# Re-balancing the last blocks of the attention and expert pipeline: four score banks, a split attention-output copy, and late roundings moved to the Vector engine

A Trainium2 kernel in raw Bass, reviewed for correctness before it was run.

## The reference

~~~python
import numpy as np
import jax
import jax.numpy as jnp
def _softmax(x, axis=-1):
    return jax.nn.softmax(x, axis=axis)
def _gelu(x):
    return jax.nn.gelu(x, approximate=True)
def _silu(x):
    return jax.nn.silu(x)
def _sigmoid(x):
    return jax.nn.sigmoid(x)
def _layernorm(x, axis=-1, eps=1e-05):
    m = jnp.mean(x, axis=axis, keepdims=True)
    v = jnp.var(x, axis=axis, keepdims=True)
    return (x - m) / jnp.sqrt(v + eps)
def _scatter_add(tgt, idx, src, axis=0):
    return tgt.at[idx].add(src)
def _segment_sum(src, seg, n):
    return jax.ops.segment_sum(src, seg, n)
kernel_name = 'mk_prb_d1_jaxref_r8_edf36e'
def setup_inputs(seed: int=0):
    np.random.seed(seed)
    _w = jnp.asarray
    def _L0_attn_setup():
        import jax, jax.numpy as jnp
        import numpy as np
        import math
        NUM_HEADS = 16
        def rotate_half(x):
            x1 = x[..., ::2]
            x2 = x[..., 1::2]
            return jnp.concatenate([-x2, x1], axis=-1)
        def rope_sin_cos(T, D):
            inv_freq = 1.0 / 10000.0 ** (jnp.arange(0, D, 2, dtype=jnp.float32) / D)
            pos = jnp.arange(T, dtype=jnp.float32)
            freqs = pos[:, None] * inv_freq[None, :]
            emb = jnp.concatenate([freqs, freqs], axis=-1)
            return (jnp.sin(emb)[None, None, :, :], jnp.cos(emb)[None, None, :, :])
        key = jax.random.key(seed)
        k1, k2, k3, k4, k5 = jax.random.split(key, 5)
        B, T, C = (2, 256, 128)
        s = 1.0 / math.sqrt(C)
        return {'x': jax.random.normal(k1, (B, T, C), dtype=jnp.float32), 'Wqkv': jax.random.normal(k2, (C, 3 * C), dtype=jnp.float32) * s, 'bqkv': jnp.zeros((3 * C,), dtype=jnp.float32), 'Wout': jax.random.normal(k3, (C, C), dtype=jnp.float32) * s, 'bout': jnp.zeros((C,), dtype=jnp.float32)}
    _L0_attn_in = _L0_attn_setup()
    def _L0_ffn_setup():
        import jax, jax.numpy as jnp
        import numpy as np
        B, S, D = (2, 256, 128)
        I = 64
        E = 16
        TOP_K = 2
        def _mlp(x, wg, wu, wd):
            return jnp.einsum('bsi,id->bsd', jax.nn.silu(x @ wg) * (x @ wu), wd)
        key = jax.random.key(seed)
        ks = jax.random.split(key, 10)
        sc_d = 1.0 / np.sqrt(D)
        sc_i = 1.0 / np.sqrt(I)
        return {'x': jax.random.normal(ks[0], (B, S, D), dtype=jnp.float32), 'gate_w': jax.random.normal(ks[1], (D, E), dtype=jnp.float32) * sc_d, 'gate_b': jnp.zeros((E,), dtype=jnp.float32), 'shared_wg': jax.random.normal(ks[2], (D, I), dtype=jnp.float32) * sc_d, 'shared_wu': jax.random.normal(ks[3], (D, I), dtype=jnp.float32) * sc_d, 'shared_wd': jax.random.normal(ks[4], (I, D), dtype=jnp.float32) * sc_i, 'experts_wg': jax.random.normal(ks[5], (E, D, I), dtype=jnp.float32) * sc_d, 'experts_wu': jax.random.normal(ks[6], (E, D, I), dtype=jnp.float32) * sc_d, 'experts_wd': jax.random.normal(ks[7], (E, I, D), dtype=jnp.float32) * sc_i}
    _L0_ffn_in = _L0_ffn_setup()
    _d = {'L0_attn_x': _L0_attn_in['x'], 'L0_attn_Wqkv': _L0_attn_in['Wqkv'], 'L0_attn_bqkv': _L0_attn_in['bqkv'], 'L0_attn_Wout': _L0_attn_in['Wout'], 'L0_attn_bout': _L0_attn_in['bout'], 'L0_ffn_gate_w': _L0_ffn_in['gate_w'], 'L0_ffn_gate_b': _L0_ffn_in['gate_b'], 'L0_ffn_shared_wg': _L0_ffn_in['shared_wg'], 'L0_ffn_shared_wu': _L0_ffn_in['shared_wu'], 'L0_ffn_shared_wd': _L0_ffn_in['shared_wd'], 'L0_ffn_experts_wg': _L0_ffn_in['experts_wg'], 'L0_ffn_experts_wu': _L0_ffn_in['experts_wu'], 'L0_ffn_experts_wd': _L0_ffn_in['experts_wd']}
    _x0 = _d['L0_attn_x']
    _d['L0_attn_x'] = jax.random.normal(jax.random.fold_in(jax.random.key(seed), 1), (8, 256, 128), dtype=_x0.dtype)
    del _x0
    return _d
def reference(L0_attn_x, L0_attn_Wqkv, L0_attn_bqkv, L0_attn_Wout, L0_attn_bout, L0_ffn_gate_w, L0_ffn_gate_b, L0_ffn_shared_wg, L0_ffn_shared_wu, L0_ffn_shared_wd, L0_ffn_experts_wg, L0_ffn_experts_wu, L0_ffn_experts_wd):
    def _L0_attn_ref(x, Wqkv, bqkv, Wout, bout):
        import jax, jax.numpy as jnp
        import numpy as np
        import math
        NUM_HEADS = 16
        def rotate_half(x):
            x1 = x[..., ::2]
            x2 = x[..., 1::2]
            return jnp.concatenate([-x2, x1], axis=-1)
        def rope_sin_cos(T, D):
            inv_freq = 1.0 / 10000.0 ** (jnp.arange(0, D, 2, dtype=jnp.float32) / D)
            pos = jnp.arange(T, dtype=jnp.float32)
            freqs = pos[:, None] * inv_freq[None, :]
            emb = jnp.concatenate([freqs, freqs], axis=-1)
            return (jnp.sin(emb)[None, None, :, :], jnp.cos(emb)[None, None, :, :])
        B, T, C = x.shape
        H = NUM_HEADS
        D = C // H
        qkv = x @ Wqkv + bqkv
        qkv = qkv.reshape(B, T, 3, H, D).transpose(2, 0, 3, 1, 4)
        q, k, v = (qkv[0], qkv[1], qkv[2])
        sin, cos = rope_sin_cos(T, D)
        q = q * cos + rotate_half(q) * sin
        k = k * cos + rotate_half(k) * sin
        scores = jnp.einsum('bhtd,bhsd->bhts', q, k) / math.sqrt(D)
        probs = jax.nn.softmax(scores, axis=-1)
        attn = jnp.einsum('bhts,bhsd->bhtd', probs, v)
        attn = attn.transpose(0, 2, 1, 3).reshape(B, T, C)
        return attn @ Wout + bout
    def _L0_ffn_ref(x, gate_w, gate_b, shared_wg, shared_wu, shared_wd, experts_wg, experts_wu, experts_wd):
        import jax, jax.numpy as jnp
        import numpy as np
        B, S, D = (2, 256, 128)
        I = 64
        E = 16
        TOP_K = 2
        def _mlp(x, wg, wu, wd):
            return jnp.einsum('bsi,id->bsd', jax.nn.silu(x @ wg) * (x @ wu), wd)
        router_logits = jax.nn.sigmoid(x @ gate_w + gate_b)
        expert_values, expert_indices = jax.lax.top_k(router_logits, k=TOP_K)
        expert_values = expert_values / jnp.sum(expert_values, axis=-1, keepdims=True)
        hg = jnp.einsum('bsd,edi->bsei', x, experts_wg)
        hu = jnp.einsum('bsd,edi->bsei', x, experts_wu)
        all_outputs = jnp.einsum('bsei,eid->bsed', jax.nn.silu(hg) * hu, experts_wd)
        selected = jnp.take_along_axis(all_outputs, expert_indices[..., None], axis=2)
        expert_weighted = jnp.sum(expert_values[..., None] * selected, axis=2)
        return x + _mlp(x, shared_wg, shared_wu, shared_wd) + expert_weighted
    x = L0_attn_x
    xn = _layernorm(x, axis=-1)
    x = x + _L0_attn_ref(xn, L0_attn_Wqkv, L0_attn_bqkv, L0_attn_Wout, L0_attn_bout) + _L0_ffn_ref(xn, L0_ffn_gate_w, L0_ffn_gate_b, L0_ffn_shared_wg, L0_ffn_shared_wu, L0_ffn_shared_wd, L0_ffn_experts_wg, L0_ffn_experts_wu, L0_ffn_experts_wd)
    return x
_drawn_inputs = setup_inputs
def setup_inputs(seed=0):
    import zlib
    import numpy as np
    out = dict(_drawn_inputs(seed))
    spreads = {'L0_attn_bqkv': (0.0, 0.1), 'L0_attn_bout': (0.0, 0.1), 'L0_ffn_gate_b': (0.0, 0.1)}
    factors = {}
    for name, (base, spread) in spreads.items():
        noise = np.random.default_rng([zlib.crc32(name.encode()), seed]).standard_normal(out[name].shape)
        drawn = base * np.exp(spread * noise) if base else spread * noise
        out[name] = jnp.asarray(drawn.astype(out[name].dtype))
    for name, factor in factors.items():
        out[name] = (out[name] * factor).astype(out[name].dtype)
    return out
~~~

## The kernel before

This version passed the check below.

Parts that the change does not touch are left out, as marked.

~~~python
import numpy as np
import concourse.bass as bass
from concourse import mybir
from contextlib import ExitStack
B, T, C, H, D = 8, 256, 128, 16, 8
E, I, TOPK = 16, 64, 2
P = 128
GB = 2
G = B // GB
GT = GB * T
NTB = GT // P
SB = T // P
NQ = 4
QB = H // NQ
NBLK = B * QB
LEAD = 4
NCH = E // 2 + 1
NCHUNKS = G * NCH
PRODUCTS = ((0, 0), (1, 0), (2, 0), (0, 1), (1, 1), (0, 2))
RUNS = (((0, 3, 0), (3, 2, 0), (5, 1, 0)), ((0, 3, 0), (3, 2, 1), (5, 1, 2)))
WRITES = sum(len(runs) for runs in RUNS)
TERMS = len(PRODUCTS)
PARTS = 3
KROWS = TERMS * D
MROW = 2 * KROWS
MROWS = 2 * PARTS
KALL = MROW + MROWS
SCALE = float(D) ** -0.5
EPS = 1e-5
CHLEAD = 6
ROUTE_STAGES = 7
SPLIT_STAGES = 5
PART_STAGES = (1, 3, 4)
FIRST, LAST = -CHLEAD, NBLK + 1
LATE_A = {
# ... lines 36 to 40 left out
    "G4a": {0: -5, 1: -1, 2: 8, 3: 16},
}
EARLY_B = {
    "G4b": {1: -4, 2: 4, 3: 12},
    "G2b": {1: -3, 2: 5, 3: 13},
    "G3b": {1: -1, 2: 8, 3: 16},
    "G5": {0: -6, 1: -2, 2: 7, 3: 15},
    "G6": {0: -5, 1: 2, 2: 9, 3: 17},
    "T2": {0: 6, 1: 10, 2: 14, 3: 18, 4: 22, 5: 26, 6: 30, 7: 33},
    "O2": {0: 11, 1: 19, 2: 27, 3: 32},
}
SPLIT_BLOCK = {
    (0, 0, 1): -6, (0, 1, 1): -5,
    (1, 0, 0): -2, (1, 0, 1): -1, (1, 1, 0): 0, (1, 1, 1): 2,
    (2, 0, 0): 6, (2, 0, 1): 7, (2, 1, 0): 9, (2, 1, 1): 10,
    (3, 0, 0): 14, (3, 0, 1): 16, (3, 1, 0): 17, (3, 1, 1): 18,
}
NORMALISE_BLOCK = {2: 3, 3: 10}
RESIDUAL_BLOCK = (1, 8, 22, 23)
SCRATCH_BLOCK = {2: 0, 3: 3, 4: 8, 5: 11, 6: 17, 7: 20}
ROUTE_AHEAD = 1
ROUTE_FIRST = (0, 0, 3, 3, 3, 3, 3)
ROUTE_START = (4, 1, 1)
def late_a(blk):
    return [(kind, of) for kind, blocks in LATE_A.items() for of, at in blocks.items() if at == blk]
def early_b(blk):
    return [(kind, of) for kind, blocks in EARLY_B.items() for of, at in blocks.items() if at == blk]
def negated_half(blk):
    return blk // 2 + 1 if blk % 2 == 0 and blk // 2 + 1 in range(2 * B) else None
def transposed_half(blk):
    return negated_half(blk - 1)
# ... lines 72 to 98 left out
def layer_kernel(nc, x, wqk, wv, bias, wout, gate_w, gate_b, swg, swu, swd, ewg, ewu, ewd,
                 cos, sin, ident, identb, iota, kones, out):
    f32, f32r, bf16, u32 = mybir.dt.float32, mybir.dt.float32r, mybir.dt.bfloat16, mybir.dt.uint32
    ALU = mybir.AluOpType
    ACT = mybir.ActivationFunctionType
    AX = mybir.AxisListType
    A_USE, B_USE, S_USE = bank_uses()
    q_dram = nc.dram_tensor("q_parts", [B, 4, NQ, KROWS, T], bf16).ap()
    k_dram = nc.dram_tensor("k_parts", [B, 4, NQ, KROWS, T], bf16).ap()
    w_dram = nc.dram_tensor("route_w", [G, E, GT], f32).ap()
    ctx = ExitStack()
    with ctx:
        def sb(name, shape, dt=f32):
            return ctx.enter_context(nc.sbuf_tensor(name, shape, dt))
        def ps(name):
            return ctx.enter_context(nc.psum_tensor(name, [P, 512], f32))
        def sem(name):
            return ctx.enter_context(nc.semaphore(name))
# ... lines 117 to 172 left out
        PV, FA, FB, Y = ps("PV"), ps("FA"), ps("FB"), ps("Y")
# ... lines 174 to 179 left out
        up_hi_ready, up_split, down_hi_ready, down_split = sem("up_hi_ready"), sem("up_split"), sem("down_hi_ready"), sem("down_split")
        xhi_ready, xlo_ready = sem("xhi_ready"), sem("xlo_ready")
        rope_added, rest_ready = sem("rope_added"), sem("rest_ready")
        parts_done = [sem("parts_done0"), sem("parts_done1")]
        scratch_done = [sem("scratch_done0"), sem("scratch_done1")]
        hat_ld = [sem(f"hat_ld{i}") for i in range(4)]
        max_ld = [sem(f"max_ld{i}") for i in range(4)]
        md_ready = sem("md_ready")
        s1_ready, s1_read, s2_ready, exp_done = sem("s1_ready"), sem("s1_read"), sem("s2_ready"), sem("exp_done")
        pv_done, pv_copied = sem("pv_done"), sem("pv_copied")
        fa_ready, fa_read, fb_ready, fb_read = sem("fa_ready"), sem("fa_read"), sem("fb_ready"), sem("fb_read")
        th_ready, gu_weighted, hid_hi_ready, hid_ready = sem("th_ready"), sem("gu_weighted"), sem("hid_hi_ready"), sem("hid_ready")
        down_done, y_copied, o_ready, out_done = sem("down_done"), sem("y_copied"), sem("o_ready"), sem("out_done")
        wtok_ready, wd_done, wbc_ld = sem("wtok_ready"), sem("wd_done"), [sem(f"wbc_ld{c}") for c in range(E // 2)]
        dve_step, pool_step = sem("dve_step"), sem("pool_step")
        block = ctx.enter_context(nc.Block())
        def chunk_group(n):
            return n // NCH, n % NCH
        def chunk_cols(c):
            return (0, I) if c == 0 else (I + (c - 1) * P, I + c * P)
        def split_stage(engine, queue, stage, w, g, slot):
            cols = slice(slot * T, (slot + 1) * T)
            whole, left, part = rope[:, w, 0, cols], rest[:, w, cols], [parts[:, w, k, cols] for k in range(PARTS)]
            if stage == 0:
                return engine.tensor_tensor(whole, whole, rope[:, w, 1, cols], ALU.add)
            if stage == 1:
# ... lines 206 to 214 left out
        def _(sp):
            sp.dma_start(x_sb[:, 0], x[0]).then_inc(ld_x[0], 16)
            sp.dma_start(ident_sb[:], ident).then_inc(ld_id, 16)
            sp.dma_start(x_sb[:, 1], x[1]).then_inc(ld_x[1], 16)
            sp.dma_start(bias_sb[:], bias).then_inc(ld_bias, 16)
# ... lines 220 to 263 left out
            def load_max(h):
                sp.wait_ge(s1_read, S_USE["M", h] + 1)
                if h >= 4:
                    sp.wait_ge(s2_ready, 2 * NQ * (h - 3))
# ... lines 268 to 270 left out
            def load_route(g, c):
# ... lines 272 to 275 left out
                if g >= 2:
                    sp.wait_ge(gu_weighted, NCH * (g - 2) + c + 2)
                for e2 in range(2):
                    sp.dma_start(wbc[I * e2:I * (e2 + 1), g % 2, c],
                                 w_dram[g, 2 * c + e2].unsqueeze(0).broadcast_to([I, GT])).then_inc(wbc_ld[c], 16)
            scratch(0)
            load_hats(0)
# ... lines 283 to 304 left out
            sp.wait_ge(o_ready, G)
            sp.dma_start(out[G - 1][:, 0:SB, :], last[:, 0:SB, :]).then_inc(out_done, 16)
            sp.wait_ge(fa_read, A_USE["O1", B - 1] + 1)
            sp.dma_start(out[G - 1][:, SB:, :], last[:, SB:, :]).then_inc(out_done, 16)
            sp.wait_ge(out_done, 16 * (G + 1))
        @block.tensor
        def _(pe):
            def split_product(bank, w_hi, w_lo, m_hi, m_lo, start=True, stop=True):
                nc.tensor.matmul(bank, w_hi, m_hi, start=start, stop=False)
                nc.tensor.matmul(bank, w_lo, m_hi, start=False, stop=False)
                return nc.tensor.matmul(bank, w_hi, m_lo, start=False, stop=stop)
            def take_a(key):
                if A_USE[key]:
                    pe.wait_ge(fa_read, A_USE[key])
            def take_b(key):
                if B_USE[key]:
                    pe.wait_ge(fb_read, B_USE[key])
            def take_s(key):
                if S_USE[key] >= 2:
                    pe.wait_ge(s1_read, S_USE[key] - 1)
                return S1[S_USE[key] % 2]
            def fill_a(kind, g):
                gp = g % 2
                if kind == "G1":
                    take_a((kind, g))
                    for t in range(NTB):
# ... lines 331 to 333 left out
                        last = nc.tensor.transpose(FA[:, t * P:(t + 1) * P], xn[:, gp, t, :], ident_sb[:])
                    last.then_inc(fa_ready, 1)
                elif kind in ("G2a", "G3a"):
                    w = 0 if kind == "G2a" else 2
                    pe.wait_ge(wqk_split, 1)
                    pe.wait_ge(xlo_ready, g + 1)
                    take_a((kind, g))
                    split_product(FA[:], wqk_hi[:, w, :], wqk_lo[:, w, :], xT_hi[:, gp], xT_lo[:, gp]).then_inc(fa_ready, 1)
                elif kind == "G4a":
                    if g == 0:
                        pe.wait_ge(ld_wv, 16)
                    take_a((kind, g))
                    for t in range(NTB):
                        last = nc.tensor.matmul(FA[:, t * P:(t + 1) * P], xT[:, gp, t * P:(t + 1) * P], wv_sb[:],
                                                start=True, stop=True)
                    last.then_inc(fa_ready, 1)
                elif kind == "T1":
                    pe.wait_ge(pv_copied, g + 1)
                    take_a((kind, g))
                    for t in range(SB):
                        for hg in range(2):
                            at = (2 * t + hg) * P
                            last = nc.tensor.transpose(FA[:, at:at + P], pv_sb[:, hg, t * P:(t + 1) * P], ident_sb[:])
                    last.then_inc(fa_ready, 1)
                elif kind == "O1":
                    pe.wait_ge(fb_read, B_USE["T2", g] + 1)
                    if g == 1:
                        pe.wait_ge(ld_wout, 16)
                    take_a((kind, g))
                    for t in range(*projected_tiles(g)):
                        last = nc.tensor.matmul(FA[:, t * P:(t + 1) * P], attnT[:, t * P:(t + 1) * P], wout_sb[:],
                                                start=True, stop=True)
                    last.then_inc(fa_ready, 1)
            def fill_b(kind, g):
                gp = g % 2
                if kind in ("G2b", "G3b"):
                    w = 1 if kind == "G2b" else 3
                    take_b((kind, g))
                    split_product(FB[:], wqk_hi[:, w, :], wqk_lo[:, w, :], xT_hi[:, gp], xT_lo[:, gp]).then_inc(fb_ready, 1)
                elif kind == "G4b":
                    if g == 0:
                        pe.wait_ge(ld_gate, 16 * (1 + NTB))
                    pe.wait_ge(fa_read, A_USE["G1", g] + 1)
                    take_b((kind, g))
                    for t in range(NTB):
                        last = nc.tensor.matmul(FB[32 * t:32 * t + 32, 0:P], gatew_sb[:], xT[:, gp, t * P:(t + 1) * P],
                                                start=True, stop=True)
                    last.then_inc(fb_ready, 1)
                elif kind == "G5":
                    take_b((kind, g))
                    pe.wait_ge(fb_read, B_USE["G4b", g] + 1)
                    nc.tensor.transpose(FB[:, 0:P], logitT[:], ident_sb[:]).then_inc(fb_ready, 1)
                elif kind == "G6":
                    pe.wait_ge(wtok_ready, g + 1)
                    take_b((kind, g))
                    nc.tensor.transpose(FB[0:NTB * E, 0:P], wtok[:].rearrange("p t e -> p (t e)"),
                                        ident_sb[:]).then_inc(fb_ready, 1)
                elif kind == "T2":
                    pe.wait_ge(fa_read, A_USE["T1", g] + 1)
                    take_b((kind, g))
                    for t in range(SB):
                        last = nc.tensor.transpose(FB[:, t * P:(t + 1) * P], attn[:, t, :], ident_sb[:])
                    last.then_inc(fb_ready, 1)
                elif kind == "O2":
                    pe.wait_ge(y_copied, g + 1)
                    take_b((kind, g))
                    for t in range(NTB):
                        last = nc.tensor.transpose(FB[:, t * P:(t + 1) * P], yT[:, gp, t * P:(t + 1) * P], ident_sb[:])
                    last.then_inc(fb_ready, 1)
            def maxima_to_rows(h):
                pe.wait_ge(md_ready, h + 1)
# ... lines 405 to 419 left out
                                            k_hat[0:MROW, slot, pair, r, :], start=True, stop=True)
                last.then_inc(s1_ready, 1)
            def exp_scores(q, i):
                b, r, hg = q // QB, q % 2, (q // 2) % 2
                pair, slot, head = NQ * hg + i, b % 2, q * NQ + i
                if q % 2 == 0 and i == 0:
                    pe.wait_ge(max_ld[(q // 2) % 4], 16 * (q // 8 + 1))
                    if q == 0:
                        pe.wait_ge(ld_kones, 32)
                if head >= 2:
                    pe.wait_ge(exp_done, head - 1)
                for s in range(SB):
                    last = nc.tensor.matmul(S2[head % 2][:, s * T:(s + 1) * T],
                                            k_hat[0:KALL, slot, pair, r, s * P:(s + 1) * P],
                                            q_hat[0:KALL, slot, pair, :], start=True, stop=True)
                last.then_inc(s2_ready, 1)
            def attend(q):
                b, r, hg = q // QB, q % 2, (q // 2) % 2
                if q % QB == 0:
                    pe.wait_ge(fa_read, A_USE["G4a", b // GB] + 1)
                    if b:
                        pe.wait_ge(pv_copied, b)
                pe.wait_ge(exp_done, NQ * (q + 1))
                for s in range(SB):
                    for j in range(NQ):
                        last = nc.tensor.matmul(PV[32 * j:32 * j + 32, hg * T:(hg + 1) * T],
                                                vx[:, (b // GB) % 2, SB * (b % GB) + s, r, NQ * hg + j, :],
                                                probs[:, (q % 2) * NQ + j, s * T:(s + 1) * T],
                                                start=(r == 0 and s == 0), stop=(r == 1 and s == SB - 1))
                last.then_inc(pv_done, 1)
            def up(n, which):
                g, c = chunk_group(n)
                lo, hi = chunk_cols(c)
                if n == 0:
                    pe.wait_ge(up_split, 1 if which == "hg" else 2)
                if c == 0:
                    pe.wait_ge(xlo_ready, g + 1)
# ... lines 457 to 464 left out
            def down(n):
# ... lines 466 to 472 left out
                split_product(Y[:], wd_hi[0:rows, c, :], wd_lo[0:rows, c, :], hid_hi[0:rows, n % 2, :],
                              hid_lo[0:rows, n % 2, :], c == 0, c == NCH - 1).then_inc(down_done, 1)
            fill_a("G1", 0)
            pe.wait_ge(wqk_split, 1)
            pe.wait_ge(xlo_ready, 1)
            for kind in ("G2", "G3"):
                fill_b(kind + "b", 0)
                fill_a(kind + "a", 0)
            fill_b("G4b", 0)
            for blk in range(FIRST, LAST + 1):
                n, q = blk + CHLEAD, blk + LEAD
                for i in range(NQ):
                    if i == 1 and 0 <= blk - 1 < NBLK:
                        attend(blk - 1)
                    if i == 2:
                        for kind, g in early_b(blk):
                            fill_b(kind, g)
                    if i == 3 and 0 <= n - 2 < NCHUNKS:
                        down(n - 2)
                    if i == 3:
                        for kind, g in late_a(blk):
                            fill_a(kind, g)
                    if 0 <= blk < NBLK:
                        exp_scores(blk, i)
                    if 0 <= q < NBLK:
                        max_scores(q, i)
                    if i == 0 and n < NCHUNKS:
                        up(n, "hg")
                    if i == 0 and transposed_half(blk) is not None:
                        maxima_to_rows(transposed_half(blk))
                    if i == 3 and n < NCHUNKS:
                        up(n, "hu")
        @block.scalar
        def _(act):
# ... lines 507 to 509 left out
            def read_a(kind, g):
                gp = g % 2
                if kind == "G1":
                    act.wait_ge(fa_ready, A_USE[kind, g] + 1)
                    if g >= 2:
                        act.wait_ge(fb_ready, B_USE["hu", NCH * (g - 1) - 1] + 1)
                    nc.scalar.activation(xT_hi[:, gp, :], FA[:], ACT.Copy).then_inc(xhi_ready, 1)
                    if g == 0:
                        act.wait_ge(xlo_ready, 1)
                    nc.scalar.activation(xT[:, gp, :], FA[:], ACT.Copy).then_inc(fa_read, 1)
                elif kind == "G4a":
                    act.wait_ge(fa_ready, A_USE[kind, g] + 1)
                    if g == 0:
                        act.wait_ge(vx_const, 1)
                    v = FA[:].rearrange("p (t a r d) -> p t a r d", t=NTB, r=2, d=D)
                    nc.scalar.activation(vx[:, gp, :, 0, :, 0:D], v[:, :, :, 0, :], ACT.Copy)
                    nc.scalar.activation(vx[:, gp, :, 1, :, 2 * D:3 * D], v[:, :, :, 1, :], ACT.Copy).then_inc(fa_read, 1)
            def read_b(kind, g):
                if kind == "G4b":
                    if g == 0:
                        act.wait_ge(ld_gate, 16 * (1 + NTB))
                    act.wait_ge(fb_ready, B_USE[kind, g] + 1)
                    nc.scalar.activation(logitT[:], FB[:, 0:P], ACT.Identity,
                                         bias=gateb_sb[:, 0:1]).then_inc(fb_read, 1)
                elif kind == "G5":
                    act.wait_ge(fb_ready, B_USE[kind, g] + 1)
                    nc.scalar.activation(sig[:].rearrange("p t e -> p (t e)"), FB[:, 0:P], ACT.Exp,
                                         scale=-1.0).then_inc(fb_read, 1)
                elif kind == "G6":
                    act.wait_ge(fb_ready, B_USE[kind, g] + 1)
                    if g:
                        act.wait_ge(wd_done, 16 * g)
                    nc.scalar.activation(wT[:], FB[0:NTB * E, 0:P], ACT.Copy).then_inc(fb_read, 1)
                    act.wait_ge(fb_read, B_USE[kind, g] + 1)
                    act.dma_start(w_dram[g].rearrange("e (b t) -> b e t", t=P), wT[:]).then_inc(wd_done, 16)
                elif kind == "T2":
                    act.wait_ge(fb_ready, B_USE[kind, g] + 1)
                    nc.scalar.activation(attnT[:, (g % GB) * T:(g % GB + 1) * T], FB[:, 0:T], ACT.Identity,
                                         bias=bias_sb[:, 4:5]).then_inc(fb_read, 1)
                elif kind == "O2":
                    act.wait_ge(fb_ready, B_USE[kind, g] + 1)
                    if g:
                        act.wait_ge(o_ready, g)
                    nc.scalar.activation(y_tok[:], FB[:], ACT.Copy).then_inc(fb_read, 1)
            act.wait_ge(stats_ready, 1)
            nc.scalar.activation(std[:, 0], veps[:, 0], ACT.Sqrt).then_inc(std_ready, 1)
            act.wait_ge(ld_wqk, 16)
            nc.scalar.activation(wqk_hi[:], wqk_sb[:], ACT.Copy).then_inc(wqk_hi_ready, 1)
            act.wait_ge(stats_ready, 2)
            nc.scalar.activation(std[:, 1], veps[:, 1], ACT.Sqrt).then_inc(std_ready, 1)
            read_a("G1", 0)
            act.wait_ge(ld_up, 64)
            nc.scalar.activation(wg_hi[:], wg_sb, ACT.Copy).then_inc(up_hi_ready, 1)
            nc.scalar.activation(wu_hi[:], wu_sb, ACT.Copy).then_inc(up_hi_ready, 1)
            act.wait_ge(ld_down, 32)
            nc.scalar.activation(wd_hi[0:I, 0, :], wd_sb[0:I, 0, :], ACT.Copy)
            nc.scalar.activation(wd_hi[:, 1:, :], wd_sb[:, 1:, :], ACT.Copy).then_inc(down_hi_ready, 1)
            for w in range(2):
                act.wait_ge(rope_added, w + 1)
                nc.scalar.activation(parts[:, w, 0, 0:T], rope[:, w, 0, 0:T], ACT.Copy).then_inc(parts_done[0], 1)
                if w == 0:
                    read_b("G4b", 0)
            for w in range(2):
                act.wait_ge(rest_ready, w + 1)
                nc.scalar.activation(parts[:, w, 1, 0:T], rest[:, w, 0:T], ACT.Copy).then_inc(parts_done[0], 1)
            act.wait_ge(stats_ready, 3)
            nc.scalar.activation(std[:, 2:], veps[:, 2:], ACT.Sqrt).then_inc(std_ready, 1)
            def exponentials(head):
                act.wait_ge(s2_ready, head + 1)
                if head >= 2 * NQ and head % NQ == 0:
                    act.wait_ge(pv_done, head // NQ - 1)
                nc.scalar.activation(probs[:, head % (2 * NQ), :], S2[head % 2][:], ACT.Exp,
                                     scale=SCALE).then_inc(exp_done, 1)
            for blk in range(FIRST, LAST + 1):
                n = blk + CHLEAD
                for i in range(NQ):
                    if i == 1 and n < NCHUNKS:
                        rows = I if n % NCH == 0 else P
                        act.wait_ge(fa_ready, A_USE["hg", n] + 1)
                        if n >= 2:
                            act.wait_ge(fb_read, B_USE["hu", n - 2] + 1)
                        nc.scalar.activation(th[0:rows, n % 2, :], FA[0:rows, :], ACT.Tanh, scale=0.5).then_inc(th_ready, 1)
                    if i == 3:
                        for kind, g in late_a(blk):
                            read_a(kind, g)
                    if 0 <= blk < NBLK:
                        exponentials(blk * NQ + i)
                    if i == 1 and blk >= 1 and blk % QB == 0:
                        b = blk // QB - 1
                        act.wait_ge(pv_done, QB * (b + 1))
                        if b:
                            act.wait_ge(fa_ready, A_USE["T1", b - 1] + 1)
                        nc.scalar.activation(pv_sb[:].rearrange("p a t -> p (a t)"), PV[:], ACT.Copy).then_inc(pv_copied, 1)
                    if i == 1:
                        for kind, g in early_b(blk):
                            read_b(kind, g)
                    if i == 2 and 0 <= n - 1 < NCHUNKS:
                        rows = I if (n - 1) % NCH == 0 else P
                        act.wait_ge(gu_weighted, n)
                        if n >= 3:
                            act.wait_ge(down_done, n - 2)
                        nc.scalar.activation(hid_hi[0:rows, (n - 1) % 2, :], gu[0:rows, (n - 1) % 2, :],
                                             ACT.Copy).then_inc(hid_hi_ready, 1)
                    if i == 3 and 0 <= n - 2 < NCHUNKS and (n - 2) % NCH == NCH - 1:
                        g = (n - 2) // NCH
                        act.wait_ge(down_done, NCH * (g + 1))
                        if g >= 2:
                            act.wait_ge(fb_ready, B_USE["O2", g - 2] + 1)
                        nc.scalar.activation(yT[:, g % 2, :], Y[:], ACT.Identity, bias=bias_sb[:, 5:6]).then_inc(y_copied, 1)
        @block.vector
        def _(dve):
# ... lines 621 to 624 left out
            def settled():
                dve.wait_ge(dve_step, steps[0])
            def after(instruction):
                step(instruction)
                settled()
# ... lines 630 to 646 left out
            def normalise(g):
                if g >= 2:
                    dve.wait_ge(resid_ready, g - 1)
                for t in range(NTB):
                    nc.vector.tensor_scalar(xn[:, g % 2, t, :], x_sb[:, g, t, :], mv[:, g, t, 0:1],
                                            rstd[:, g, t:t + 1], ALU.subtract, ALU.mult).then_inc(xn_ready, 1)
            def route(g, stage):
                s16, t2 = sig[:, :, 0:E], top[:, :, 0:TOPK]
                if stage == 0:
                    dve.wait_ge(fb_read, B_USE["G5", g] + 1)
                    step(nc.vector.tensor_scalar(s16, s16, 1.0, None, ALU.add))
                elif stage == 1:
# ... lines 659 to 687 left out
            def maxima_to_rows(h):
# ... lines 689 to 692 left out
                nc.vector.tensor_copy(mT[0:MROWS * NQ, h % 2, :],
                                      S1[use % 2].bitcast(bf16)[0:MROWS * NQ, 0:T]).then_inc(s1_read, 1)
            def read_a(kind, g):
                if kind in ("G2a", "G3a"):
                    w = 0 if kind == "G2a" else 1
                    if g:
                        dve.wait_ge(parts_done[1], PARTS * (2 * g - 1 + w))
                    dve.wait_ge(fa_ready, A_USE[kind, g] + 1)
                    nc.vector.scalar_tensor_tensor(rope[:, w, 0, :], FA[:], bias_sb[:, 2 * w:2 * w + 1], cos_sb[:],
                                                   ALU.add, ALU.mult).then_inc(fa_read, 1)
                elif kind == "O1":
                    first, end = projected_tiles(g)
                    into = resid[:, (g // GB) % 2, first:end, :].rearrange("p t c -> p (t c)")
                    dve.wait_ge(resid_ready, g // GB + 1)
                    if g == B - 1:
                        dve.wait_ge(o_ready, G)
                    dve.wait_ge(fa_ready, A_USE[kind, g] + 1)
                    nc.vector.tensor_tensor(into, into, FA[:, first * P:end * P], ALU.add).then_inc(fa_read, 1)
                elif kind == "T1":
                    dve.wait_ge(fa_ready, A_USE[kind, g] + 1)
                    both = FA[:].rearrange("p (u a k) -> p u a k", u=2 * SB, k=2 * D)
                    after(nc.vector.reciprocal(rden[:], both[:, :, :, D]))
                    if g:
                        dve.wait_ge(fb_ready, B_USE["T2", g - 1] + 1)
                    nc.vector.tensor_tensor(attn[:].rearrange("p t (u a d) -> p (t u) a d", u=2, d=D),
                                            both[:, :, :, 0:D],
                                            rden[:].unsqueeze(3).broadcast_to([P, 2 * SB, 2 * NQ, D]),
                                            ALU.mult).then_inc(fa_read, 1)
            def read_b(kind, g):
                if kind in ("G2b", "G3b"):
                    w = 0 if kind == "G2b" else 1
                    if g == 0:
                        dve.wait_ge(ld_rope, 32)
                        dve.wait_ge(ld_bias, 16)
                    dve.wait_ge(fb_ready, B_USE[kind, g] + 1)
                    nc.vector.scalar_tensor_tensor(rope[:, w, 1, :], FB[:], bias_sb[:, 2 * w + 1:2 * w + 2], sin_sb[:],
                                                   ALU.add, ALU.mult).then_inc(fb_read, 1)
            nc.vector.memset(k_hat[0:MROW, 0].rearrange("p a r t -> p (a r t)").bitcast(u32), 0).then_inc(hat_zeroed, 1)
            moments([0])
# ... lines 732 to 738 left out
            dve.wait_ge(xhi_ready, 1)
            nc.vector.tensor_tensor(xT_lo[:, 0, :], FA[:], xT_hi[:, 0, :].bitcast(f32), ALU.subtract).then_inc(xlo_ready, 1)
            inverse_std([1], 2)
            normalise(1)
            moments([2])
            for w, kind in enumerate(("G2", "G3")):
                read_b(kind + "b", 0)
                read_a(kind + "a", 0)
                dve.wait_ge(fa_read, A_USE[kind + "a", 0] + 1)
                dve.wait_ge(fb_read, B_USE[kind + "b", 0] + 1)
                split_stage(nc.vector, dve, 0, w, 0, 0).then_inc(rope_added, 1)
                if w == 0:
# ... lines 751 to 759 left out
            for blk in range(FIRST, LAST + 1):
# ... lines 761 to 764 left out
                for i in range(NQ):
                    if i == 0 and 0 <= n - 1 < NCHUNKS:
                        m = n - 1
                        rows = I if m % NCH == 0 else P
                        dve.wait_ge(fb_ready, B_USE["hu", m] + 1)
                        dve.wait_ge(fa_read, A_USE["hg", m] + 1)
                        if m >= 2:
                            dve.wait_ge(hid_ready, m - 1)
                        nc.vector.tensor_tensor(gu[0:rows, m % 2, :], FB[0:rows, :], th[0:rows, m % 2, :],
                                                ALU.mult).then_inc(fb_read, 1)
                    if i == 3:
                        for kind, g in late_a(blk):
                            read_a(kind, g)
                    if 0 <= q < NBLK:
# ... lines 779 to 782 left out
                        nc.vector.tensor_reduce(mx[:, (q // QB) % 2, (q // 2) % 2, :, q % 2, i],
                                                S1[use % 2][:].rearrange("p (t s) -> p t s", t=SB),
                                                axis=AX.X, op=ALU.max).then_inc(s1_read, 1)
                    if i == 0 and transposed_half(blk) is not None:
                        maxima_to_rows(transposed_half(blk))
                    if i == 0 and n < NCHUNKS:
                        rows = I if n % NCH == 0 else P
                        dve.wait_ge(th_ready, n + 1)
                        nc.vector.scalar_tensor_tensor(th[0:rows, n % 2, :], th[0:rows, n % 2, :], 1.0,
                                                       FA[0:rows, :], ALU.add, ALU.mult).then_inc(fa_read, 1)
                    if i == 1:
                        for kind, g in early_b(blk):
                            read_b(kind, g)
                    for g, stage in route_stages(blk, i):
                        route(g, stage)
        @block.gpsimd
        def _(pool):
            steps = [0]
            def after(instruction):
                steps[0] += 1
                instruction.then_inc(pool_step, 1)
                pool.wait_ge(pool_step, steps[0])
            nc.gpsimd.memset(gatew_sb[:], 0.0)
# ... lines 806 to 815 left out
            def split_batch(w, g, slot):
                kind = ("G2", "G3")[w]
                pool.wait_ge(fa_read, A_USE[kind + "a", g] + 1)
                pool.wait_ge(fb_read, B_USE[kind + "b", g] + 1)
                for stage in range(SPLIT_STAGES):
                    instruction = split_stage(nc.gpsimd, pool, stage, w, g, slot)
# ... lines 822 to 827 left out
            def negate_maxima(h):
# ... lines 829 to 831 left out
                left = mrest[:].rearrange("p (a j) -> p a j", j=NQ)
                pool.wait_ge(s1_read, S_USE["max", 2 * NQ * (h + 1) - 1] + 1)
                if h:
                    pool.wait_ge(s1_ready, S_USE["M", h - 1] + 1)
                after(nc.gpsimd.tensor_scalar(part[0], m, -1.0, 1.0, ALU.mult, ALU.mult))
                after(nc.gpsimd.tensor_tensor(left, m, part[0], ALU.add))
                after(nc.gpsimd.tensor_scalar(part[1], left, -1.0, 1.0, ALU.mult, ALU.mult))
                after(nc.gpsimd.tensor_tensor(left, left, part[1], ALU.add))
                nc.gpsimd.tensor_scalar(part[2], left, -1.0, 1.0, ALU.mult, ALU.mult).then_inc(md_ready, 1)
            def residual(g):
                pool.wait_ge(xn_ready, NTB * (g + 1))
# ... lines 843 to 845 left out
            def xt_low(g):
                pool.wait_ge(fa_read, A_USE["G1", g] + 1)
                nc.gpsimd.tensor_tensor(xT_lo[:, g % 2, :], xT[:, g % 2, :], xT_hi[:, g % 2, :].bitcast(f32),
                                        ALU.subtract).then_inc(xlo_ready, 1)
# ... lines 850 to 856 left out
            for blk in range(FIRST, LAST + 1):
# ... lines 858 to 861 left out
                if 0 <= m < NCHUNKS:
                    g, c = chunk_group(m)
                    pool.wait_ge(fb_read, B_USE["hu", m] + 1)
                    if c == 0:
                        nc.gpsimd.tensor_scalar(gu[0:I, m % 2, :], gu[0:I, m % 2, :], 0.5, 1.0,
                                                ALU.mult, ALU.mult).then_inc(gu_weighted, 1)
                    else:
                        pool.wait_ge(wbc_ld[c - 1], 32 * (g + 1))
                        nc.gpsimd.tensor_tensor(gu[:, m % 2, :], gu[:, m % 2, :], wbc[:, g % 2, c - 1, :],
                                                ALU.mult).then_inc(gu_weighted, 1)
                for kind, g in late_a(blk):
                    if kind == "G1":
# ... lines 874 to 882 left out
                if 0 <= m < NCHUNKS:
                    rows = I if m % NCH == 0 else P
                    pool.wait_ge(hid_hi_ready, m + 1)
                    nc.gpsimd.tensor_tensor(hid_lo[0:rows, m % 2, :], gu[0:rows, m % 2, :],
                                            hid_hi[0:rows, m % 2, :].bitcast(f32), ALU.subtract).then_inc(hid_ready, 1)
# ... lines 888 to 897 left out
def rope_tables():
# ... lines 899 to 902 left out
    return (np.tile(np.cos(angle).astype(np.float32), (1, GB)),
            np.tile((np.sin(angle) * sign).astype(np.float32), (1, GB)))
def kernel(**inputs):
# ... lines 906 to 918 left out
    arrays = {
# ... lines 920 to 931 left out
        "iota": np.tile(np.arange(E, dtype=np.float32), (P, 1)),
# ... lines 933 to 936 left out
    for name, array in arrays.items():
        array = np.ascontiguousarray(array)
        feeds[f"in_{name}"] = array
        args.append(nc.dram_tensor(f"in_{name}", array.shape, mybir.dt.from_np(array.dtype), kind="ExternalInput").ap())
    args.append(nc.dram_tensor("out", [G, P, NTB, C], mybir.dt.float32, kind="ExternalOutput").ap())
# ... lines 942 to 945 left out
~~~

## The change

After block 27 no score maxima remain, so the two S1 PSUM banks and much of the Vector engine fall idle while the Scalar engine is still busy with exponentials. The change lets the last eight heads rotate over S2 and S1 together and issues their score products at the head of the block. It moves two PV evacuations and the last three hidden roundings to the Vector engine. The last batch's attention output is copied, transposed and normalised in two halves, the first through FB while the second is still being computed.

~~~diff
--- before.py
+++ after.py
@@ -46,8 +46,9 @@
     "G3b": {1: -1, 2: 8, 3: 16},
     "G5": {0: -6, 1: -2, 2: 7, 3: 15},
     "G6": {0: -5, 1: 2, 2: 9, 3: 17},
     "T2": {0: 6, 1: 10, 2: 14, 3: 18, 4: 22, 5: 26, 6: 30, 7: 33},
+    "T1b": {7: 31},
     "O2": {0: 11, 1: 19, 2: 27, 3: 32},
 }
 SPLIT_BLOCK = {
     (0, 0, 1): -6, (0, 1, 1): -5,
@@ -58,8 +59,11 @@
 NORMALISE_BLOCK = {2: 3, 3: 10}
 RESIDUAL_BLOCK = (1, 8, 22, 23)
 SCRATCH_BLOCK = {2: 0, 3: 3, 4: 8, 5: 11, 6: 17, 7: 20}
 ROUTE_AHEAD = 1
+NO_MAXIMA = NBLK - LEAD
+FOUR_BANKS = NBLK - 2
+LAST_ROUNDINGS = NO_MAXIMA + CHLEAD - 1
 ROUTE_FIRST = (0, 0, 3, 3, 3, 3, 3)
 ROUTE_START = (4, 1, 1)
 def late_a(blk):
     return [(kind, of) for kind, blocks in LATE_A.items() for of, at in blocks.items() if at == blk]
@@ -185,15 +189,18 @@
         hat_ld = [sem(f"hat_ld{i}") for i in range(4)]
         max_ld = [sem(f"max_ld{i}") for i in range(4)]
         md_ready = sem("md_ready")
         s1_ready, s1_read, s2_ready, exp_done = sem("s1_ready"), sem("s1_read"), sem("s2_ready"), sem("exp_done")
-        pv_done, pv_copied = sem("pv_done"), sem("pv_copied")
+        pv_done, pv_copied, pv_half_copied = sem("pv_done"), sem("pv_copied"), sem("pv_half_copied")
         fa_ready, fa_read, fb_ready, fb_read = sem("fa_ready"), sem("fa_read"), sem("fb_ready"), sem("fb_read")
         th_ready, gu_weighted, hid_hi_ready, hid_ready = sem("th_ready"), sem("gu_weighted"), sem("hid_hi_ready"), sem("hid_ready")
         down_done, y_copied, o_ready, out_done = sem("down_done"), sem("y_copied"), sem("o_ready"), sem("out_done")
         wtok_ready, wd_done, wbc_ld = sem("wtok_ready"), sem("wd_done"), [sem(f"wbc_ld{c}") for c in range(E // 2)]
         dve_step, pool_step = sem("dve_step"), sem("pool_step")
         block = ctx.enter_context(nc.Block())
+        def exp_bank(head):
+            banks = S2 + S1 if head >= NQ * FOUR_BANKS else S2
+            return banks[head % len(banks)]
         def chunk_group(n):
             return n // NCH, n % NCH
         def chunk_cols(c):
             return (0, I) if c == 0 else (I + (c - 1) * P, I + c * P)
@@ -350,9 +357,9 @@
                 elif kind == "T1":
                     pe.wait_ge(pv_copied, g + 1)
                     take_a((kind, g))
                     for t in range(SB):
-                        for hg in range(2):
+                        for hg in range(2) if g < B - 1 else (1,):
                             at = (2 * t + hg) * P
                             last = nc.tensor.transpose(FA[:, at:at + P], pv_sb[:, hg, t * P:(t + 1) * P], ident_sb[:])
                     last.then_inc(fa_ready, 1)
                 elif kind == "O1":
@@ -387,8 +394,14 @@
                     pe.wait_ge(wtok_ready, g + 1)
                     take_b((kind, g))
                     nc.tensor.transpose(FB[0:NTB * E, 0:P], wtok[:].rearrange("p t e -> p (t e)"),
                                         ident_sb[:]).then_inc(fb_ready, 1)
+                elif kind == "T1b":
+                    pe.wait_ge(pv_half_copied, 1)
+                    take_b((kind, g))
+                    for t in range(SB):
+                        last = nc.tensor.transpose(FB[:, 2 * t * P:(2 * t + 1) * P], pv_sb[:, 0, t * P:(t + 1) * P], ident_sb[:])
+                    last.then_inc(fb_ready, 1)
                 elif kind == "T2":
                     pe.wait_ge(fa_read, A_USE["T1", g] + 1)
                     take_b((kind, g))
                     for t in range(SB):
@@ -425,12 +438,17 @@
                 if q % 2 == 0 and i == 0:
                     pe.wait_ge(max_ld[(q // 2) % 4], 16 * (q // 8 + 1))
                     if q == 0:
                         pe.wait_ge(ld_kones, 32)
-                if head >= 2:
-                    pe.wait_ge(exp_done, head - 1)
+                if head < NQ * FOUR_BANKS + 2:
+                    if head >= 2:
+                        pe.wait_ge(exp_done, head - 1)
+                elif head < NQ * FOUR_BANKS + 4:
+                    pe.wait_ge(s1_read, len(S_USE))
+                else:
+                    pe.wait_ge(exp_done, head - 3)
                 for s in range(SB):
-                    last = nc.tensor.matmul(S2[head % 2][:, s * T:(s + 1) * T],
+                    last = nc.tensor.matmul(exp_bank(head)[:, s * T:(s + 1) * T],
                                             k_hat[0:KALL, slot, pair, r, s * P:(s + 1) * P],
                                             q_hat[0:KALL, slot, pair, :], start=True, stop=True)
                 last.then_inc(s2_ready, 1)
             def attend(q):
@@ -438,8 +456,10 @@
                 if q % QB == 0:
                     pe.wait_ge(fa_read, A_USE["G4a", b // GB] + 1)
                     if b:
                         pe.wait_ge(pv_copied, b)
+                if q == NBLK - 2:
+                    pe.wait_ge(pv_half_copied, 1)
                 pe.wait_ge(exp_done, NQ * (q + 1))
                 for s in range(SB):
                     for j in range(NQ):
                         last = nc.tensor.matmul(PV[32 * j:32 * j + 32, hg * T:(hg + 1) * T],
@@ -480,8 +500,11 @@
                 fill_a(kind + "a", 0)
             fill_b("G4b", 0)
             for blk in range(FIRST, LAST + 1):
                 n, q = blk + CHLEAD, blk + LEAD
+                if FOUR_BANKS <= blk < NBLK:
+                    for i in range(NQ):
+                        exp_scores(blk, i)
                 for i in range(NQ):
                     if i == 1 and 0 <= blk - 1 < NBLK:
                         attend(blk - 1)
                     if i == 2:
@@ -491,9 +514,9 @@
                         down(n - 2)
                     if i == 3:
                         for kind, g in late_a(blk):
                             fill_a(kind, g)
-                    if 0 <= blk < NBLK:
+                    if 0 <= blk < FOUR_BANKS:
                         exp_scores(blk, i)
                     if 0 <= q < NBLK:
                         max_scores(q, i)
                     if i == 0 and n < NCHUNKS:
@@ -577,9 +600,9 @@
             def exponentials(head):
                 act.wait_ge(s2_ready, head + 1)
                 if head >= 2 * NQ and head % NQ == 0:
                     act.wait_ge(pv_done, head // NQ - 1)
-                nc.scalar.activation(probs[:, head % (2 * NQ), :], S2[head % 2][:], ACT.Exp,
+                nc.scalar.activation(probs[:, head % (2 * NQ), :], exp_bank(head)[:], ACT.Exp,
                                      scale=SCALE).then_inc(exp_done, 1)
             for blk in range(FIRST, LAST + 1):
                 n = blk + CHLEAD
                 for i in range(NQ):
@@ -593,18 +616,22 @@
                         for kind, g in late_a(blk):
                             read_a(kind, g)
                     if 0 <= blk < NBLK:
                         exponentials(blk * NQ + i)
-                    if i == 1 and blk >= 1 and blk % QB == 0:
+                    if i == 1 and 1 <= blk < NO_MAXIMA and blk % QB == 0:
                         b = blk // QB - 1
                         act.wait_ge(pv_done, QB * (b + 1))
                         if b:
                             act.wait_ge(fa_ready, A_USE["T1", b - 1] + 1)
                         nc.scalar.activation(pv_sb[:].rearrange("p a t -> p (a t)"), PV[:], ACT.Copy).then_inc(pv_copied, 1)
+                    if i == 1 and blk == NBLK:
+                        act.wait_ge(pv_done, NBLK)
+                        act.wait_ge(pv_half_copied, 1)
+                        nc.scalar.activation(pv_sb[:, 1, :], PV[:, T:], ACT.Copy).then_inc(pv_copied, 1)
                     if i == 1:
                         for kind, g in early_b(blk):
                             read_b(kind, g)
-                    if i == 2 and 0 <= n - 1 < NCHUNKS:
+                    if i == 2 and 0 <= n - 1 < LAST_ROUNDINGS:
                         rows = I if (n - 1) % NCH == 0 else P
                         act.wait_ge(gu_weighted, n)
                         if n >= 3:
                             act.wait_ge(down_done, n - 2)
@@ -707,8 +734,11 @@
                     if g == B - 1:
                         dve.wait_ge(o_ready, G)
                     dve.wait_ge(fa_ready, A_USE[kind, g] + 1)
                     nc.vector.tensor_tensor(into, into, FA[:, first * P:end * P], ALU.add).then_inc(fa_read, 1)
+                elif kind == "T1" and g == B - 1:
+                    dve.wait_ge(fa_ready, A_USE[kind, g] + 1)
+                    attention_half(FA, 1).then_inc(fa_read, 1)
                 elif kind == "T1":
                     dve.wait_ge(fa_ready, A_USE[kind, g] + 1)
                     both = FA[:].rearrange("p (u a k) -> p u a k", u=2 * SB, k=2 * D)
                     after(nc.vector.reciprocal(rden[:], both[:, :, :, D]))
@@ -717,9 +747,24 @@
                     nc.vector.tensor_tensor(attn[:].rearrange("p t (u a d) -> p (t u) a d", u=2, d=D),
                                             both[:, :, :, 0:D],
                                             rden[:].unsqueeze(3).broadcast_to([P, 2 * SB, 2 * NQ, D]),
                                             ALU.mult).then_inc(fa_read, 1)
+            def attention_half(bank, hg):
+                both = bank[:].rearrange("p (t u a k) -> p t u a k", t=SB, u=2, k=2 * D)[:, :, hg]
+                rden_half = rden[:].rearrange("p (t u) a -> p t u a", u=2)[:, :, hg]
+                after(nc.vector.reciprocal(rden_half, both[:, :, :, D]))
+                attn_half = attn[:].rearrange("p t (u a d) -> p t u a d", u=2, d=D)[:, :, hg]
+                return nc.vector.tensor_tensor(attn_half, both[:, :, :, 0:D],
+                                               rden_half.unsqueeze(3).broadcast_to([P, SB, 2 * NQ, D]), ALU.mult)
+            def round_hidden(m):
+                dve.wait_ge(gu_weighted, m + 1)
+                dve.wait_ge(down_done, m - 1)
+                nc.vector.tensor_copy(hid_hi[:, m % 2, :], gu[:, m % 2, :]).then_inc(hid_hi_ready, 1)
             def read_b(kind, g):
+                if kind == "T1b":
+                    dve.wait_ge(fb_ready, B_USE[kind, g] + 1)
+                    dve.wait_ge(fb_ready, B_USE["T2", g - 1] + 1)
+                    attention_half(FB, 0).then_inc(fb_read, 1)
                 if kind in ("G2b", "G3b"):
                     w = 0 if kind == "G2b" else 1
                     if g == 0:
                         dve.wait_ge(ld_rope, 32)
@@ -789,11 +834,21 @@
                         rows = I if n % NCH == 0 else P
                         dve.wait_ge(th_ready, n + 1)
                         nc.vector.scalar_tensor_tensor(th[0:rows, n % 2, :], th[0:rows, n % 2, :], 1.0,
                                                        FA[0:rows, :], ALU.add, ALU.mult).then_inc(fa_read, 1)
+                    if i == 1 and blk == NO_MAXIMA:
+                        dve.wait_ge(pv_done, blk)
+                        dve.wait_ge(fa_ready, A_USE["T1", B - 3] + 1)
+                        nc.vector.tensor_copy(pv_sb[:].rearrange("p a t -> p (a t)"), PV[:]).then_inc(pv_copied, 1)
+                    if i == 1 and blk == NBLK - 2:
+                        dve.wait_ge(pv_done, blk)
+                        dve.wait_ge(fa_ready, A_USE["T1", B - 2] + 1)
+                        nc.vector.tensor_copy(pv_sb[:, 0, :], PV[:, 0:T]).then_inc(pv_half_copied, 1)
                     if i == 1:
                         for kind, g in early_b(blk):
                             read_b(kind, g)
+                    if i == 2 and LAST_ROUNDINGS <= n - 1 < NCHUNKS:
+                        round_hidden(n - 1)
                     for g, stage in route_stages(blk, i):
                         route(g, stage)
         @block.gpsimd
         def _(pool):
~~~

## The check

The check is the build for the chip, then a run in the instruction-level simulator with its race detector on. The run must end, and the outputs must be finite and agree with the reference within bounds. The ways it can end:

A. it passes
B. a data race: two accesses to the same memory (SBUF, PSUM or DRAM) that nothing orders, a PSUM bank conflict among them
C. a semaphore race: a wait that different increments can meet, or an increment or clear that is not ordered with a wait and can change what the wait sees
D. deadlock or hang: instructions wait on each other for ever, whether the build finds the cycle, the simulator stops, or the run times out
E. NaN or inf turns up in an output or on the way
F. wrong values: finite, but they differ from the reference by more than the check allows
G. a read of memory that was never written or still holds another tile's data, or an access out of bounds
H. the build refuses the kernel: no space, an operand or instruction that the hardware rules do not allow, or a check of the builder such as low-precision accumulation
I. the chip stops the program with an error

## The review, before the run

Constants: NBLK = 32, NCHUNKS = 36, NO_MAXIMA = 28, FOUR_BANKS = 30, LAST_ROUNDINGS = 33.

**Score banks (largest change).** Heads 120–127 use `(S2 + S1)[head % 4]`.
- Heads 120 and 121 take S2[0] and S2[1]. They wait `exp_done >= head - 1` (119, 120), so heads 118 and 119 have been read.
- Heads 122 and 123 take S1 and wait `s1_read >= len(S_USE)`. That is 128 maxima plus 16 transposes, 144 in all, every one incremented by the Vector engine.
- The last S1 read is `maxima_to_rows(15)` at Vector block 29, i = 0. It needs only PE work from block 29, so the wait at PE block 30 can be met.
- Heads 124–127 wait `exp_done >= head - 3` (121–124), so the head four earlier has been read.
- The Scalar engine uses the same `exp_bank(head)`.

**Hoisted `exp_scores`.** In block 30 all four products precede `attend(29)`.
- `exponentials(120)` needs `pv_done >= 29`, which `attend(28)` gave in PE block 29.
- In block 31, head 127 needs exp_done 124, all from Scalar block 30. That block's `read_b("T2", 6)` needs only PE block 30, i = 2. There is no cycle.
- `probs` reuse is unchanged.

**PV and pv_sb.**
- The Scalar engine copies batches 0–5 (blocks 4–24), the Vector engine batch 6 (block 28), and the last batch is split.
- `pv_copied` therefore runs 6, 7, 8 across two engines. Increment 7 follows `pv_done >= 28`, behind `attend(24)`, which waited for 6. Increment 8 follows `pv_done >= 32`, behind `attend(28)`, which waited for 7. No wait can be met by the wrong increment.
- q = 28 and 29 have hg = 0, and q = 30 and 31 have hg = 1. After `pv_done >= 30`, `PV[:, 0:T]` is final.
- `attend(30)` waits `pv_half_copied`, so PE does not write the bank during the Vector read. Its `start=True` clears written-bits, not data, as the Trainium skill's PSUM page says; nothing accumulates on the first half again.
- pv_sb reuse: the half copy waits for T1 of batch 6. The Scalar copy of half 1 inherits that through `pv_half_copied`.

**FB and T1b.**
- The use order at the end is hu 35, T2 6, T1b 7, O2 3, T2 7. Each has one `fb_ready` and one `fb_read`.
- The Scalar `read_b` ignores T1b; the Vector engine increments for it. `take_b` for O2 waits for that read.
- `bank_uses()` is not shown. B_USE is keyed by kind and index, and `fill_b` is driven by `early_b`, so the new entry should be numbered there too.

**attn and rden.**
- The T1b half of `attn` is written after T2 6 has read the old one, by `fb_ready`.
- T2 7 is ordered after half 1 by `fa_read`, and after half 0 by `take_b`, whose count includes T1b.
- The reciprocal-to-multiply dependency still goes through `after`.
- Shapes: bank view [P,2,8,16], rden_half [P,2,8], attn_half [P,2,8,8], with t stride 2P matching `at = (2 * t + hg) * P`. T1 7 writes only the hg = 1 columns of FA, and only those are read.

**Hidden rounding.**
- The Vector engine takes m = 33, 34, 35 (c = 6, 7, 8), all full 128 rows. The Scalar engine stops at m = 32.
- `hid_hi_ready` 34 comes after `gu_weighted` 34. Pool issues that after waiting `hid_hi_ready >= 33`, so the hand-over is ordered.
- `down_done >= m - 1` covers `down(m - 2)` reading the slot; that product needs Pool's `hid_lo(m - 2)` first.
- The gu slot is rewritten only after `hid_ready >= m - 1`.
- Waits at Vector block 28, i = 2 need Pool block 28 before its `hid_lo`, and `down(31)` from PE block 27. There is no cycle.
- Numerics: a Vector copy replaces a Scalar Copy into `hid_hi`. `hid_lo` is computed from whatever `hid_hi` holds, so a rounding difference would be mostly compensated. The Vector engine computes in fp32 internally, by the Trainium skill's VectorE page.

**Least trusted place.** The handovers of `pv_copied` and `hid_hi_ready` from Scalar to Vector, together with the hidden `bank_uses()`. Both handovers close through existing waits.

Chances: A 0.90, B 0.03, C 0.02, D 0.02, E 0.003, F 0.012, G 0.005, H 0.008, I 0.002.

Forecast: A.

## The result

The version passed the check.

## An earlier try

An earlier version of this change failed with a data race:

~~~text
PsumBankConflict: PSUM bank conflict (core 0): PE WRITE(PV) and the earlier DVE READ(PV) both use PSUM bank 4, partitions 0-31, and nothing orders them: the earlier instruction is DVE instruction #385 and engine PE is only synchronized with DVE instructions through #383. Two engines may not access one 2048-byte PSUM bank within the same 32-partition quadrant at the same time, reads included and whether or not their bytes overlap (here partitions 0-127 on DVE and 0-31 on PE): the bank is one single-ported RAM per partition and the hardware does not arbitrate. On trn2 the NEFF runs to completion and NRT reports TRAINIUM_NC_ERROR_TYPE_PSUM_COLLISION (NRT_EXEC_COMPLETED_WITH_ERR, code 1004), a colliding read can return corrupted data and a colliding Activation or DVE write is mostly dropped; measured for every pairing of a PE write, an Activation read or write and a DVE read or write in one block, clean across quadrants and across banks. Order the two with a semaphore wait, or put them on different banks. (neuron-cc's scheduler fences such pairs, in a pass concourse does not run; Tile serializes the accesses to each PSUM bank.)
[cut]
~~~

From that version to this one:

~~~diff
--- before.py
+++ after.py
@@ -451,18 +451,20 @@
                                             k_hat[0:KALL, slot, pair, r, s * P:(s + 1) * P],
                                             q_hat[0:KALL, slot, pair, :], start=True, stop=True)
                 last.then_inc(s2_ready, 1)
             def attend(q):
                 b, r, hg = q // QB, q % 2, (q // 2) % 2
                 if q % QB == 0:
                     pe.wait_ge(fa_read, A_USE["G4a", b // GB] + 1)
                     if b:
                         pe.wait_ge(pv_copied, b)
+                if q == NBLK - 2:
+                    pe.wait_ge(pv_half_copied, 1)
                 pe.wait_ge(exp_done, NQ * (q + 1))
                 for s in range(SB):
                     for j in range(NQ):
                         last = nc.tensor.matmul(PV[32 * j:32 * j + 32, hg * T:(hg + 1) * T],
                                                 vx[:, (b // GB) % 2, SB * (b % GB) + s, r, NQ * hg + j, :],
                                                 probs[:, (q % 2) * NQ + j, s * T:(s + 1) * T],
                                                 start=(r == 0 and s == 0), stop=(r == 1 and s == SB - 1))
                 last.then_inc(pv_done, 1)
             def up(n, which):
@@ -831,20 +833,20 @@
                     if i == 0 and n < NCHUNKS:
                         rows = I if n % NCH == 0 else P
                         dve.wait_ge(th_ready, n + 1)
                         nc.vector.scalar_tensor_tensor(th[0:rows, n % 2, :], th[0:rows, n % 2, :], 1.0,
                                                        FA[0:rows, :], ALU.add, ALU.mult).then_inc(fa_read, 1)
                     if i == 1 and blk == NO_MAXIMA:
                         dve.wait_ge(pv_done, blk)
                         dve.wait_ge(fa_ready, A_USE["T1", B - 3] + 1)
                         nc.vector.tensor_copy(pv_sb[:].rearrange("p a t -> p (a t)"), PV[:]).then_inc(pv_copied, 1)
-                    if i == 0 and blk == NBLK - 1:
-                        dve.wait_ge(pv_done, blk - 1)
+                    if i == 1 and blk == NBLK - 2:
+                        dve.wait_ge(pv_done, blk)
                         dve.wait_ge(fa_ready, A_USE["T1", B - 2] + 1)
                         nc.vector.tensor_copy(pv_sb[:, 0, :], PV[:, 0:T]).then_inc(pv_half_copied, 1)
                     if i == 1:
                         for kind, g in early_b(blk):
                             read_b(kind, g)
                     if i == 2 and LAST_ROUNDINGS <= n - 1 < NCHUNKS:
                         round_hidden(n - 1)
                     for g, stage in route_stages(blk, i):
                         route(g, stage)
~~~

## Which parts matter

Each of these was run through the same check:

- the change without its part at lines 429 to 484 (from `if head >= 2:`) of the kernel before: deadlocked ("DeadlockException: Deadlock detected! / simulate(): machine quiescent with 37 timeline(s) still parked — deadlock: /   core 0 I-2285: parked on DeviceAcquire { device: Engine { engine: PE, component: WAIT_STAGE }, role: OTHER, parts: DeviceParts { mask: 65535, mode: 0 } }")

## Why

The version holds because each resource that changed owner near the end still has a wait between the old access and the new one. Only one of those places was tested on its own, by the earlier try.

**PV, bank 4.** This is the narrowest place.
- The Vector engine reads `PV[:, 0:T]` for the last batch. `attend(30)` has q = 30, so hg = 1, and it writes `PV[:, T:]` in the same bank.
- The columns are disjoint. The Trainium skill's PSUM page says that does not help: two engines may not use one bank and quadrant together.
- The earlier try read the half in Vector block 31 at i = 0. `attend(30)` stood in PE block 31 at i = 1 with only `pe.wait_ge(exp_done, NQ * (q + 1))`, which a Scalar increment meets. The detector refused exactly that: "engine PE is only synchronized with DVE instructions through #383" against a read that was "#385".
- Now `if q == NBLK - 2:` guards `pe.wait_ge(pv_half_copied, 1)`, and the copy increments that semaphore.
- The wait cannot deadlock with the copy. In PE order `attend(29)` (block 30) comes before `attend(30)` (block 31). The copy needs `pv_done` 30, which `attend(29)` supplies. It also waits for T1 of batch 6, whose place is in the lines left out; T2 of batch 6 in PE block 30 waits for the read of that T1, so PE must issue it earlier.
- The same diff moved the copy to block 30, i = 1. Whether the wait alone would have been enough was not run.

**Four score banks.** Heads 120 and 121 return to S2 after `exp_done` 119 and 120, which cover heads 118 and 119.
- Heads 122 and 123 enter S1 after `pe.wait_ge(s1_read, len(S_USE))`. By the visible loops that is 128 reductions plus 16 transposes.
- The last Vector read of S1 is the copy of half 15's transpose in block 29, so the count can be reached in PE block 30.
- Heads 124 to 127 wait for `exp_done` 121 to 124, each the head four earlier in the same bank.
- Head 120 also waits on `max_ld` for half 15, and `load_max` first waits `s1_read` for that half's copy. By reading, that chain already orders the S1 reads before these heads, so the explicit wait states an order that exists without it (not run; the lines that increment `max_ld` are left out).

**Left-out part.** Without the change's part at lines 429 to 484 the run deadlocked. By reading, that part holds the new score-bank waits, the PE's use of `exp_bank`, the `pv_half_copied` wait in `attend` and the new loop that issues heads 120 to 127; of these, leaving out the loop accounts for a deadlock. The later guard `if 0 <= blk < FOUR_BANKS:` still withholds them from the old place.
- In Scalar order, `exponentials(120)` at block 30, i = 0 is the first waiter, on `s2_ready` 121.
- In PE order, `attend(30)` in block 31 needs `exp_done` 124, and nothing before it fills head 120. Both sides park, PE there at the latest.
- By this reading the two loop edits belong together. The run does not test the bank waits one by one. The message names a PE wait stage but no semaphore.

**pv_sb.** `pv_copied` counts 7 (Vector, batch 6) and 8 (Scalar, last half). `attend(24)` needs 6 before 7 can be earned, and `attend(28)` needs 7 before 8. The Vector copies wait for T1 of batches 5 and 6. The Scalar half inherits the second wait through `act.wait_ge(pv_half_copied, 1)`.

**FB, attn.** T1b adds one `fb_ready` and one `fb_read`. The Vector engine writes the half of `attn` after the T2 6 transpose has signalled, and `take_b` for T2 7 counts the T1b read. The numbering comes from `bank_uses()`, whose body is left out; the pass agrees with it.

**hid_hi.** The Scalar engine stops at m = 32 and the Vector engine takes 33 to 35. Pool waits for `hid_hi_ready` 33 before it gives `gu_weighted` 34, so the two incrementers cannot change places. If both ranges included one chunk, the count would run ahead (not run).

## On a chip

The pass does not settle how the chip rounds the Vector copy into `hid_hi` compared with the Scalar copy it replaces; nothing shown measures that, though `hid_lo` is computed from whatever was stored. It also says nothing of whether the tail became faster. The PV and score-bank ordering rests on semaphore waits in the code, which address the collision that the skill's PSUM page describes.

## The review in hindsight

The review was right. The deciding step on PV was "`attend(30)` waits `pv_half_copied`, so PE does not write the bank during the Vector read." It judged by bank rather than by column range, and the earlier try, which lacked that wait and made the copy later, ended in a data race.

Its counts for S1, `len(S_USE)` as 128 plus 16 with the last read in block 29, also closed the question of whether heads 122 and 123 could ever start.

One modest flaw is the ranking. It named the `pv_copied` and `hid_hi_ready` handovers as least trusted, although existing waits order both. The PV half copy rests on a single new wait and is where the earlier try broke.

## What to carry to other kernels

When an engine evacuates part of a PSUM bank while the PE still fills the rest, look for a wait on the reader's own completion before the next matmul into that bank; disjoint columns do not separate them. When work moves to another place in a program or to another engine, check that the old site's guard and the new site's guard cover every trip between them, because here the removal without the insertion deadlocked. When a bank gets a new use, match each new writer with the last reader of that physical bank.
